# A change to a kernel

A Trainium2 kernel in Tile for eight cores. Each change is traced through the code before it is run; then its result is given, and at the end why.

## The inputs

From the reference program:

~~~python
kernel_name = 'mk_adaln_d1_jaxref_r8_e8062f'
~~~

The reference program's inputs, by name, type and shape, before any split over the cores:

~~~text
L0_attn_src: bfloat16 [4, 1024, 128]
L0_attn_ln1_g: bfloat16 [128]
L0_attn_ln1_b: bfloat16 [128]
L0_attn_ln2_g: bfloat16 [128]
L0_attn_ln2_b: bfloat16 [128]
L0_attn_W1: bfloat16 [128, 512]
L0_attn_b1: bfloat16 [512]
L0_attn_W2: bfloat16 [512, 128]
L0_attn_b2: bfloat16 [128]
L0_ffn_gate_w: bfloat16 [8, 128]
L0_ffn_w1: bfloat16 [8, 512, 128]
L0_ffn_b1: bfloat16 [8, 512]
L0_ffn_w2: bfloat16 [8, 128, 512]
L0_ffn_b2: bfloat16 [8, 128]
L0_ffn_sw1: bfloat16 [512, 128]
L0_ffn_sb1: bfloat16 [512]
L0_ffn_sw2: bfloat16 [128, 512]
L0_ffn_sb2: bfloat16 [128]
L0_c: bfloat16 [4, 128]
L0_wmod: bfloat16 [128, 768]
~~~

## The kernel

This version passes the check below.

~~~python
import numpy as np
import ml_dtypes
from concourse import bass, mybir
from concourse.libnrt import (
    PhysicalAddress,
    get_dma_mask_from_physical,
    logical_to_physical_core_id,
)
BF = mybir.dt.bfloat16
F32 = mybir.dt.float32
I32 = mybir.dt.int32
ACT = mybir.ActivationFunctionType
OP = mybir.AluOpType
AX = mybir.AxisListType
ET = mybir.EngineType
def input_shard_spec():
    return {
        "L0_attn_src": (("core_a", "core_b"), None, None),
        "L0_c": (("core_a", "core_b"), None),
    }
def _consts():
    ident = np.eye(128, dtype=np.float32)
    a = np.arange(128)[:, None]
    b = np.arange(64)[None, :]
    band = ((b <= a) & (a <= b + 64)).astype(np.float32)
    perm = np.zeros((2, 128, 128), np.float32)
    nsum = np.zeros((2, 128, 128), np.float32)
    for t in range(2):
        for gg in range(2):
            for r in range(32):
                perm[t, 32 * (2 * t + gg) + r, 64 * gg + r] = 1.0
            for i in range(4):
                head = 4 * (2 * t + gg) + i
                nsum[t, 8 * head : 8 * head + 8, 64 * gg + 32 + i] = -1.0
    mean = np.eye(128, dtype=np.float32)
    mean[127, :] = -1.0
    mean[:, 127] = 0.0
    wide = np.concatenate([ident, band, -1.0e30 * (1.0 - band), perm[0], perm[1], nsum[0], nsum[1], mean], axis=1)
    r = np.arange(128)
    cols = np.zeros((128, 12), np.float32)
    for gg in range(2):
        for i in range(4):
            q = r - 64 * gg
            cols[:, 4 * gg + i] = ((q >= 8 * i) & (q < 8 * i + 8)) | (q == 32 + i)
    q = r % 64
    cols[:, 8] = q < 32
    cols[:, 9] = (q >= 32) & (q < 36)
    cols[:, 10] = r < 127
    cols[:, 11] = r == 127
    par = np.zeros((2, 128, 10), np.float32)
    for h in range(2):
        t = 64 * np.arange(8)[None, :] + np.arange(128)[:, None]
        ok = (t >= 32) & (t < 544)
        if h == 1:
            ok |= t < 32
        else:
            ok |= t >= 544
        par[h, :, :8] = ok
        par[h, :, 8] = h
        par[h, :, 9] = 1 - h
    wide = np.concatenate([wide.astype(ml_dtypes.bfloat16), cols.view(ml_dtypes.bfloat16)], axis=1)
    return wide, par.reshape(256, 10)
def kernel(tc, ins, outs):
    nc = tc.nc
    V, S, G, T, Y = nc.vector, nc.scalar, nc.gpsimd, nc.tensor, nc.sync
    out = outs[0]
    wide_np, par_np = _consts()
    wide_d = nc.inline_tensor(wide_np, name="k_wide")
    par_d = nc.inline_tensor(par_np, name="k_par")
    x = ins["L0_attn_src"].rearrange("b s d -> (b s) d")
    pid = V.partition_id()
    hb = pid % 2
    with (
        tc.sbuf_pool(name="sb", bufs=1) as sb,
        tc.psum_pool(name="ps", bufs=1) as ps,
    ):
        BUFS = {"big": 2, "hd": 2, "o": 1, "y": 1, "tp0": 1, "tp1": 1}
        def bank(shape, tag, dt=F32):
            return ps.tile(shape, dt, name="ps_" + tag, tag=tag, bufs=BUFS[tag])
        def tp_tile(h, shape):
            return bank(shape, "tp%d" % h, BF)
        xm = sb.tile([128, 4, 128], BF, name="xm")
        xa = sb.tile([128, 8, 128], BF, name="xa")
        xh = sb.tile([64, 128], BF, name="xh")
        par2 = sb.tile([128, 2, 10], F32, name="par2")
        par = sb.tile([128, 10], F32, name="par")
        wide = sb.tile([128, 920], BF, name="wide")
        kc = sb.tile([128, 10], F32, name="kc")
        onec = sb.tile([128, 1], BF, name="onec")
        SEL = sb.tile([128, 2, 2, 128], BF, name="SEL")
        ccol = sb.tile([128, 1], BF, name="ccol")
        wmod = sb.tile([128, 768], BF, name="wmod")
        rst = sb.tile([14, 128], BF, name="rst")
        bflat = sb.tile([1, 9, 512], BF, name="bflat")
        e127 = sb.tile([1, 128], BF, name="e127")
        b2a = sb.tile([9, 128], BF, name="b2a")
        b2r = sb.tile([1, 128], BF, name="b2r")
        g2b = sb.tile([128, 2, 128], BF, name="g2b")
        W1 = sb.tile([128, 512], BF, name="W1")
        W2 = sb.tile([128, 4, 128], BF, name="W2")
        w1T = sb.tile([128, 9, 512], BF, name="w1T")
        w2T = sb.tile([128, 4, 9, 128], BF, name="w2T")
        every = sb.tile([128, 7, 2, 2, 128], BF, name="every")
        G.memset(kc[:, 0:1], float(np.exp(-1.0)))
        G.memset(kc[:, 1:2], 1e-5)
        G.memset(kc[:, 2:4], -0.5)
        for k, v in enumerate((1.0, 0.0, 1.0, 0.0, 1.44, 0.09)):
            G.memset(kc[:, 4 + k : 5 + k], v)
        G.memset(onec[:], 1.0)
        G.memset(e127[:], 0.0)
        G.memset(e127[:, 127:128], 1.0)
        G.memset(SEL[:], 0.0)
        S.preload_act_table_set("natural_log_exp_and_others")
        def row(name):
            return ins[name].rearrange("(a d) -> a d", a=1)
        Y.dma_start(out=xa[:], in_=x.rearrange("(i p) d -> p i d", p=128))
        Y.dma_start(out=xh[:], in_=x[480:544, :])
        Y.dma_start(out=par2[:], in_=par_d.rearrange("(h p) n -> p h n", h=2))
        S.dma_start(out=ccol[:], in_=ins["L0_c"].rearrange("a (p o) -> p (a o)", o=1))
        S.dma_start(out=wmod[:], in_=ins["L0_wmod"][:, :])
        S.dma_start(out=wide[:], in_=wide_d[:, :])
        def load_w1(lo, hi):
            src = ins["L0_ffn_sw1"][:, :] if lo == 8 else ins["L0_ffn_w1"][lo:hi].rearrange("e f d -> (e f) d")
            Y.dma_start_transpose(out=w1T[:, lo:hi, :].rearrange("p e f -> p (e f)").unsqueeze(1), in_=src)
        def load_w2(lo, hi):
            src = ins["L0_ffn_sw2"][:, :] if lo == 8 else ins["L0_ffn_w2"][lo:hi].rearrange("e d f -> (e d) f")
            Y.dma_start_transpose(out=w2T[:, :, lo:hi, :].rearrange("p c e d -> p c (e d)"), in_=src)
        load_w1(8, 9)
        Y.dma_start(out=bflat[:, 8, :], in_=row("L0_ffn_sb1"))
        Y.dma_start(out=bflat[:, 0:8, :], in_=ins["L0_ffn_b1"].rearrange("(a e) f -> a e f", a=1))
        load_w1(0, 2)
        load_w2(8, 9)
        Y.dma_start(out=g2b[:, 0, :], in_=ins["L0_attn_ln2_g"][:].partition_broadcast(128))
        Y.dma_start(out=g2b[:, 1, :], in_=ins["L0_attn_ln2_b"][:].partition_broadcast(128))
        Y.dma_start(out=b2a[0:8, :], in_=ins["L0_ffn_b2"][:, :])
        Y.dma_start(out=b2a[8:9, :], in_=row("L0_ffn_sb2"))
        Y.dma_start(out=b2r[:], in_=row("L0_attn_b2"))
        Y.dma_start(out=rst[0:1, :], in_=row("L0_attn_ln1_g"))
        Y.dma_start(out=rst[1:2, :], in_=row("L0_attn_ln1_b"))
        Y.dma_start(out=rst[2:10, :], in_=ins["L0_ffn_gate_w"][:, :])
        Y.dma_start(out=rst[10:14, :], in_=ins["L0_attn_b1"].rearrange("(c p) -> c p", p=128))
        Y.dma_start(out=W1[:], in_=ins["L0_attn_W1"][:, :])
        Y.dma_start(out=W2[:], in_=ins["L0_attn_W2"].rearrange("(c p) d -> p c d", p=128))
        load_w2(0, 2)
        load_w1(2, 8)
        load_w2(2, 8)
        cols = wide[:, 896:920].bitcast(F32)
        mean = wide[:, 768:896]
        ident = wide[:, 0:128]
        band = wide[:, 128:192]
        negb = wide[:, 192:256]
        perm = [wide[:, 256:384], wide[:, 384:512]]
        nsum = [wide[:, 512:640], wide[:, 640:768]]
        def rstd(out_, var):
            S.activation(out=out_, in_=var, func=ACT.Ln, bias=kc[0 : out_.shape[0], 1:2])
            S.activation(out=out_, in_=out_, func=ACT.Exp, scale=-0.5)
        def stats(mv, src, name):
            p = src.shape[0]
            st = sb.tile([128, 6], F32, name=name)
            V.bn_stats(out=st[0:p, :], in_=src)
            V.bn_aggr(out=mv, in_=st[0:p, :])
        th = sb.tile([128, 1], F32, name="th")
        sil = sb.tile([128, 3], BF, name="sil")
        mv1 = sb.tile([128, 5, 2], F32, name="mv1")
        rs1 = sb.tile([128, 5], F32, name="rs1")
        nm1 = sb.tile([128, 5], F32, name="nm1")
        st1 = sb.tile([128, 5, 6], F32, name="st1")
        xn = sb.tile([128, 4, 128], BF, name="xn")
        xnh = sb.tile([64, 128], BF, name="xnh")
        cs = sb.tile([128, 4], F32, name="cs")
        halo = sb.tile([128, 2, 2], F32, name="halo")
        lim = sb.tile([128, 2], F32, name="lim")
        okb = sb.tile([128, 2], BF, name="okb")
        oki = sb.tile([1, 1], I32, name="oki")
        hT = [sb.tile([128, 320], BF, name="hT%d" % h) for h in range(2)]
        sq = [sb.tile([128, 256], BF, name="sq%d" % h) for h in range(2)]
        rows = sb.tile([128, 2, 128], F32, name="rows")
        arow = sb.tile([128, 2, 128], F32, name="arow")
        G.tensor_tensor(out=th[:], in0=kc[:, 0:1], in1=ccol[:], op=OP.pow)
        with tc.manual_schedule(engines={ET.DVE, ET.Activation, ET.PE}):
            V.memset(mv1[:, 4, :], 1.0)
            V.tensor_copy(out=xm[:], in_=xa[:, bass.ds(hb * 4, 4), :])
            V.bn_stats(out=st1[:, 0, :], in_=xm[:, 0, :])
            V.bn_stats(out=st1[:, 1, :], in_=xm[:, 1, :])
            V.tensor_scalar(out=th[:], in0=th[:], scalar1=1.0, scalar2=None, op0=OP.add)
            V.bn_stats(out=st1[0:64, 4, :], in_=xh[:])
            V.reciprocal(out=th[:], in_=th[:])
            V.bn_stats(out=st1[:, 2, :], in_=xm[:, 2, :])
            V.tensor_tensor(out=sil[:, 0:1], in0=ccol[:], in1=th[:], op=OP.mult)
            V.tensor_tensor(out=th[:], in0=ccol[:], in1=th[:], op=OP.mult)
            V.bn_stats(out=st1[:, 3, :], in_=xm[:, 3, :])
            V.tensor_tensor(out=th[:], in0=th[:], in1=sil[:, 0:1], op=OP.subtract)
            V.bn_aggr(out=mv1[:, 0, :], in_=st1[:, 0, :])
            V.bn_aggr(out=mv1[:, 1, :], in_=st1[:, 1, :])
            V.tensor_copy(out=sil[:, 1:2], in_=th[:])
            V.bn_aggr(out=mv1[0:64, 4, :], in_=st1[0:64, 4, :])
            V.bn_aggr(out=mv1[:, 2, :], in_=st1[:, 2, :])
            V.tensor_tensor(out=sil[:, 2:3], in0=th[:], in1=sil[:, 1:2], op=OP.subtract)
            V.bn_aggr(out=mv1[:, 3, :], in_=st1[:, 3, :])
            rstd(rs1[:], mv1[:, :, 1])
            modp = bank([128, 4], "o")
            for k, src in enumerate((1, 0, 4, 3)):
                for q in range(3):
                    T.matmul(modp[:, k : k + 1], lhsT=wmod[:, 128 * src : 128 * src + 128], rhs=sil[:, q : q + 1], start=(q == 0), stop=(q == 2))
            V.tensor_copy(out=par[:], in_=par2[:, bass.ds(hb, 1), :].rearrange("p a n -> p (a n)"))
            V.scalar_tensor_tensor(out=nm1[:], in0=mv1[:, :, 0], scalar=-1.0, in1=rs1[:], op0=OP.mult, op1=OP.mult)
            V.tensor_scalar(out=xn[:, 0, :], in0=xm[:, 0, :], scalar1=mv1[:, 0, 0:1], scalar2=rs1[:, 0:1], op0=OP.subtract, op1=OP.mult)
            V.tensor_scalar(out=xn[:, 1, :], in0=xm[:, 1, :], scalar1=mv1[:, 1, 0:1], scalar2=rs1[:, 1:2], op0=OP.subtract, op1=OP.mult)
            for i in (2, 3):
                S.activation(out=xn[:, i, :], in_=xm[:, i, :], func=ACT.Identity, scale=rs1[:, i : i + 1], bias=nm1[:, i : i + 1])
            V.tensor_tensor(out=cs[:], in0=modp[:], in1=kc[:, 4:8], op=OP.add)
            V.tensor_scalar(out=xnh[:], in0=xh[:], scalar1=mv1[0:64, 4, 0:1], scalar2=rs1[0:64, 4:5], op0=OP.subtract, op1=OP.mult)
            V.tensor_tensor(out=lim[:], in0=cs[:, 0:2], in1=cs[:, 0:2], op=OP.mult)
            V.tensor_tensor(out=okb[:], in0=lim[:], in1=kc[:, 8:10], op=OP.is_le)
            Mx = sb.tile([128, 128], BF, name="Mx")
            G.tensor_scalar(out=Mx[:], in0=mean, scalar1=cs[:, 2:3], scalar2=None, op0=OP.mult)
            G.tensor_copy(out=Mx[:, 127:128], in_=cs[:, 3:4])
            for s_ in range(2):
                V.tensor_scalar(out=halo[:, s_, :], in0=cs[:, 0:2], scalar1=par[:, 8 + s_ : 9 + s_], scalar2=None, op0=OP.mult)
            okp = bank([1, 1], "y")
            tp = tp_tile(0, [128, 576])
            tph = tp[:, 512:576]
            for i in range(2):
                T.transpose(tp[:, 128 * i : 128 * i + 128], xn[:, i, :], ident)
            T.transpose(tph, xnh[:], wide[0:64, 0:64])
            T.transpose(tp[:, 256:384], xn[:, 2, :], ident)
            T.matmul(okp[:], lhsT=okb[:, 0:1], rhs=onec[:], start=True, stop=False)
            T.matmul(okp[:], lhsT=okb[:, 1:2], rhs=onec[:], start=False, stop=True)
            T.transpose(tp[:, 384:512], xn[:, 3, :], ident)
            tphs = tph[:, bass.ds(32 - hb * 32, 32)]
            V.tensor_copy(out=oki[:], in_=okp[:])
            V.tensor_scalar(out=hT[0][:, 32:320], in0=tp[:, 0:288], scalar1=cs[:, 0:1], scalar2=cs[:, 1:2], op0=OP.mult, op1=OP.add)
            V.tensor_scalar(out=hT[0][:, 0:32], in0=tphs, scalar1=halo[:, 0, 0:1], scalar2=halo[:, 0, 1:2], op0=OP.mult, op1=OP.add)
            V.tensor_tensor(out=sq[0][:], in0=hT[0][:, 32:288], in1=hT[0][:, 32:288], op=OP.mult)
            S.activation(out=sq[1][:], in_=tp[:, 256:512], func=ACT.Square, scale=cs[:, 0:1], bias=cs[:, 1:2])
            S.activation(out=hT[1][:, 0:288], in_=tp[:, 224:512], func=ACT.Identity, scale=cs[:, 0:1], bias=cs[:, 1:2])
            ops0 = [bank([128, 320], "big") for _ in range(2)]
            for t in range(2):
                T.matmul(ops0[t][:], lhsT=perm[t], rhs=hT[0][:], start=True, stop=False)
        def fold(e, tag, eng):
            wp = bank([128, 512], tag)
            T.matmul(wp[:], lhsT=Mx[:], rhs=w1T[:, e, :], start=True, stop=False)
            T.matmul(wp[:], lhsT=e127[:], rhs=bflat[:, e, :], start=False, stop=True)
            eng(out=w1T[:, e, :], in_=wp[:])
        okr = nc.values_load(oki[0:1, 0:1], engines=[ET.PE, ET.DVE, ET.Pool], min_val=0, max_val=256)
        with tc.If(okr < 256):
            hm = sb.tile([128, 16], F32, name="hm")
            V.tensor_reduce(out=hm[:], in_=ident.rearrange("p (h d) -> p h d", d=8), axis=AX.X, op=OP.add)
            neg = sb.tile([128, 192], F32, name="neg")
            G.memset(neg[:], 0.0)
            G.affine_select(out=neg[:], in_=neg[:], pattern=[[1, 192]], compare_op=OP.is_ge, fill=-3.0e38, base=0, channel_multiplier=-1)
            G.affine_select(out=neg[:], in_=neg[:], pattern=[[-1, 192]], compare_op=OP.is_ge, fill=-3.0e38, base=64, channel_multiplier=1)
            for h in range(2):
                for i in range(2):
                    mx = sb.tile([128, 16], F32, name="mx", tag="mx", bufs=2)
                    for hd in range(16):
                        hq = sb.tile([128, 128], BF, name="hq", tag="hq", bufs=2)
                        V.tensor_scalar(out=hq[:], in0=hT[h][:, 32 + 128 * i : 160 + 128 * i], scalar1=hm[:, hd : hd + 1], scalar2=None, op0=OP.mult)
                        sc = bank([128, 192], "hd")
                        T.matmul(sc[:], lhsT=hq[:], rhs=hT[h][:, 128 * i : 128 * i + 192], start=True, stop=True)
                        sm = sb.tile([128, 192], F32, name="sm", tag="sm", bufs=2)
                        V.tensor_tensor(out=sm[:], in0=sc[:], in1=neg[:], op=OP.add)
                        V.tensor_reduce(out=mx[:, hd : hd + 1], in_=sm[:], axis=AX.X, op=OP.max)
                    mf = sb.tile([128, 16, 8], BF, name="mf", tag="mf", bufs=2)
                    V.memset(mf[:], 0.0)
                    V.tensor_copy(out=mf[:, :, 0], in_=mx[:])
                    mt = tp_tile(1, [128, 128])
                    T.transpose(mt[:], mf[:].rearrange("p h d -> p (h d)"), ident)
                    V.tensor_copy(out=sq[h][:, 128 * i : 128 * i + 128], in_=mt[:])
        V.tensor_scalar(out=hT[1][:, 288:320], in0=tphs, scalar1=halo[:, 1, 0:1], scalar2=halo[:, 1, 1:2], op0=OP.mult, op1=OP.add)
        rowp = bank([128, 2, 128], "hd")
        for k, src in enumerate((2, 5)):
            for q in range(3):
                T.matmul(rowp[:, k, :], lhsT=sil[:, q : q + 1].to_broadcast([128, 128]), rhs=wmod[:, 128 * src : 128 * src + 128], start=(q == 0), stop=(q == 2))
        S.copy(out=rows[:], in_=rowp[:])
        S.activation(out=arow[:], in_=rowp[:], func=ACT.Abs)
        g1 = sb.tile([128, 2, 128], F32, name="g1")
        gbr = sb.tile([128, 128], BF, name="gbr")
        G.tensor_scalar(out=arow[:], in0=arow[:], scalar1=0.25, scalar2=None, op0=OP.max)
        G.tensor_scalar(out=g1[:], in0=rows[:], scalar1=0.0, scalar2=2.0, op0=OP.is_ge, op1=OP.mult)
        G.tensor_scalar(out=g1[:], in0=g1[:], scalar1=-1.0, scalar2=None, op0=OP.add)
        G.tensor_tensor(out=g1[:], in0=g1[:], in1=arow[:], op=OP.mult)
        G.tensor_copy(out=gbr[:], in_=g1[:, 1, :])
        for w in range(2):
            for hp in range(2):
                G.tensor_copy(out=SEL[64 * hp : 64 * hp + 64, w, hp, 64 * w : 64 * w + 64], in_=wide[64 * hp : 64 * hp + 64, 64 * hp : 64 * hp + 64])
        Grow = sb.tile([128, 128], BF, name="Grow")
        Brow = sb.tile([128, 128], F32, name="Brow")
        G.tensor_tensor(out=Grow[:], in0=g1[:, 0, :], in1=g2b[:, 0, :], op=OP.mult)
        G.tensor_tensor(out=Brow[:], in0=g1[:, 0, :], in1=g2b[:, 1, :], op=OP.mult)
        xB = sb.tile([128, 4, 128], F32, name="xB")
        G.tensor_tensor(out=xB[:], in0=xm[:], in1=Brow[:].unsqueeze(1).to_broadcast([128, 4, 128]), op=OP.add)
        G.tensor_tensor(out=b2a[:], in0=b2a[:], in1=g1[0:9, 1, :], op=OP.mult)
        ones = sb.tile([1, 128], BF, name="ones")
        G.memset(ones[:], 1.0)
        order = [0, 8, 1, 2, 3, 4, 5, 6, 7]
        for e in (8, 0, 1, 2, 3, 4, 5, 6, 7):
            G.tensor_tensor(out=w2T[:, :, e, :], in0=w2T[:, :, e, :], in1=gbr[:].unsqueeze(1).to_broadcast([128, 4, 128]), op=OP.mult)
        mv2 = [sb.tile([128, 2, 2], F32, name="mv2%d" % h) for h in range(2)]
        def operands(h):
            KA = sb.tile([128, 2, 320], BF, name="KA%d" % h)
            QR = sb.tile([128, 2, 256], BF, name="QR%d" % h)
            QX = sb.tile([128, 2, 8, 256], BF, name="QX%d" % h)
            VW = sb.tile([128, 4, 16, 9], BF, name="VW%d" % h)
            for t in range(2):
                if h == 0:
                    big = ops0[t]
                else:
                    big = bank([128, 320], "big")
                    T.matmul(big[:], lhsT=perm[t], rhs=hT[h][:], start=True, stop=False)
                T.matmul(big[:, 32:288], lhsT=nsum[t], rhs=sq[h][:], start=False, stop=True)
                (S.copy if h == 0 else V.tensor_copy)(out=QR[:, t, :], in_=big[:, 32:288])
                S.activation(out=KA[:, t, :], in_=big[:], func=ACT.Identity, scale=cols[:, 8:9], bias=cols[:, 9:10])
            for i in range(8):
                if h == 0 and i >= 6:
                    S.activation(out=QX[:, :, i, :], in_=QR[:], func=ACT.Identity, scale=cols[:, i : i + 1])
                else:
                    V.tensor_scalar(out=QX[:, :, i, :], in0=QR[:], scalar1=cols[:, i : i + 1], scalar2=None, op0=OP.mult)
            tpv = tp_tile(h, [128, 4, 128])
            for j in range(4):
                T.transpose(tpv[:, j, :], hT[h][:, 64 * j : 64 * j + 128], ident)
            V.tensor_copy(out=VW[:, :, :, 0:8], in_=tpv[:].rearrange("p j (h d) -> p j h d", d=8))
            G.tensor_copy(out=VW[:, :, :, 8], in_=par[:, 4 * h : 4 * h + 4].unsqueeze(2).to_broadcast([128, 4, 16]))
            return KA, QX, VW
        def window(h, j, KA, QX, VW, oT):
            for t in range(2):
                big = bank([128, 8, 64], "big")
                T.matmul(big[:], lhsT=KA[:, t, 64 * j : 64 * j + 128], rhs=QX[:, t, :, 64 * j : 64 * j + 64], start=True, stop=(h == 1 and t == 1))
                P2 = sb.tile([128, 8, 64], BF, name="P2", tag="P2", bufs=6)
                if h == 0 or t == 0:
                    T.matmul(big[:], lhsT=ident, rhs=negb.unsqueeze(1).to_broadcast([128, 8, 64]), start=False, stop=True)
                    S.activation(out=P2[:], in_=big[:], func=ACT.Exp)
                else:
                    P = sb.tile([128, 8, 64], BF, name="P", tag="P", bufs=3)
                    S.activation(out=P[:], in_=big[:], func=ACT.Exp)
                    V.tensor_tensor(out=P2[:], in0=P[:], in1=band.unsqueeze(1).to_broadcast([128, 8, 64]), op=OP.mult)
                for i in range(4):
                    pr = 4 * t + i
                    T.matmul(
                        oT[:, j % 2, pr, :],
                        lhsT=P2[:, 2 * i : 2 * i + 2, :].rearrange("p a q -> p (a q)"),
                        rhs=VW[:, j, 2 * pr : 2 * pr + 2, :].rearrange("p a d -> p (a d)"),
                        start=True, stop=True,
                    )
        def merge(h, ti, oT, y1):
            rden = sb.tile([128, 2, 8, 2], F32, name="rden%d%d" % (h, ti))
            att = sb.tile([128, 2, 8, 2, 8], BF, name="att%d%d" % (h, ti))
            o5 = oT[:].rearrange("p w a (b d) -> p w a b d", d=9)
            V.reciprocal(out=rden[:], in_=o5[:, :, :, :, 8])
            for w in range(2):
                V.tensor_tensor(out=att[:, w], in0=o5[:, w, :, :, 0:8], in1=rden[:, w].unsqueeze(3).to_broadcast([128, 8, 2, 8]), op=OP.mult)
            T.matmul(y1[:, ti, :], lhsT=hT[h][:, 32 + 128 * ti : 160 + 128 * ti], rhs=ident, start=True, stop=False)
            for hp in range(2):
                dst = y1[:, ti, :].rearrange("p (a b d) -> p a b d", b=2, d=8)[:, :, hp, :]
                for w in range(2):
                    T.matmul(dst, lhsT=SEL[:, w, hp, :], rhs=att[:, w, :, hp, :], start=False, stop=(w == 1 and hp == 1))
            stats(mv2[h][:, ti, :], y1[:, ti, :], "st2%d%d" % (h, ti))
        def rstd2(out_, mv, name):
            if name.endswith("0"):
                return rstd(out_, mv[:, :, 1])
            ve = sb.tile([128, 2], F32, name=name)
            G.tensor_scalar(out=ve[:], in0=mv[:, :, 1], scalar1=1e-5, scalar2=None, op0=OP.add)
            G.tensor_tensor(out=out_, in0=ve[:], in1=kc[:, 2:4], op=OP.pow)
        acc = [sb.tile([128, 2, 128], F32, name="acc%d" % h) for h in range(2)]
        xT = [sb.tile([128, 256], BF, name="xT%d" % h) for h in range(2)]
        h4T = [sb.tile([128, 256], BF, name="h4T%d" % h) for h in range(2)]
        def chain(h, y1):
            rs2 = sb.tile([128, 2], F32, name="rs2%d" % h)
            rstd2(rs2[:], mv2[h], "ve2%d" % h)
            xn2 = sb.tile([128, 2, 128], BF, name="xn2%d" % h)
            tp2 = tp_tile(h, [128, 2, 128])
            for i in range(2):
                V.tensor_scalar(out=xn2[:, i, :], in0=y1[:, i, :], scalar1=mv2[h][:, i, 0:1], scalar2=rs2[:, i : i + 1], op0=OP.subtract, op1=OP.mult)
                T.transpose(tp2[:, i, :], xn2[:, i, :], ident)
            x1T = sb.tile([128, 256], BF, name="x1T%d" % h)
            V.tensor_scalar(out=x1T[:], in0=tp2[:].rearrange("p i n -> p (i n)"), scalar1=RT[:, 0:1], scalar2=RT[:, 1:2], op0=OP.mult, op1=OP.add)
            f1 = sb.tile([128, 4, 256], BF, name="f1%d" % h)
            for c2 in range(2):
                big = bank([128, 2, 256], "big" if h else "hd")
                for u in range(2):
                    c = 2 * c2 + u
                    T.matmul(big[:, u, :], lhsT=W1[:, 128 * c : 128 * c + 128], rhs=x1T[:], start=True, stop=True)
                    if u:
                        S.activation(out=f1[:, c, :], in_=big[:, u, :], func=ACT.Relu, bias=BT[:, c : c + 1])
                    else:
                        V.tensor_scalar(out=f1[:, c, :], in0=big[:, u, :], scalar1=BT[:, c : c + 1], scalar2=0.0, op0=OP.add, op1=OP.max)
            y2 = bank([128, 2, 128], "big" if h else "y")
            mv3 = sb.tile([128, 2, 2], F32, name="mv3%d" % h)
            rs3 = sb.tile([128, 2], F32, name="rs3%d" % h)
            for i in range(2):
                T.matmul(y2[:, i, :], lhsT=ones[:], rhs=b2r[:], start=True, stop=False)
                T.matmul(y2[:, i, :], lhsT=x1T[:, 128 * i : 128 * i + 128], rhs=ident, start=False, stop=False)
                for c in range(4):
                    T.matmul(y2[:, i, :], lhsT=f1[:, c, 128 * i : 128 * i + 128], rhs=W2[:, c, :], start=False, stop=(c == 3))
                stats(mv3[:, i, :], y2[:, i, :], "st3%d%d" % (h, i))
            rstd2(rs3[:], mv3, "ve3%d" % h)
            yn = sb.tile([128, 2, 128], F32, name="yn%d" % h)
            mv4 = sb.tile([128, 2, 2], F32, name="mv4%d" % h)
            rs4 = sb.tile([128, 2], F32, name="rs4%d" % h)
            for i in range(2):
                V.scalar_tensor_tensor(out=yn[:, i, :], in0=y2[:, i, :], scalar=mv3[:, i, 0:1], in1=Grow[:], op0=OP.subtract, op1=OP.mult)
            for i in range(2):
                V.scalar_tensor_tensor(out=acc[h][:, i, :], in0=yn[:, i, :], scalar=rs3[:, i : i + 1], in1=xB[:, 2 * h + i, :], op0=OP.mult, op1=OP.add)
                stats(mv4[:, i, :], acc[h][:, i, :], "st4%d%d" % (h, i))
            rstd2(rs4[:], mv4, "ve4%d" % h)
            if h == 0:
                dum = sb.tile([128, 2], F32, name="dum")
                S.activation(out=dum[:], in_=rs4[:], func=ACT.Gelu)
            xn4 = sb.tile([128, 2, 128], BF, name="xn4%d" % h)
            tp4 = tp_tile(h, [128, 2, 128])
            for i in range(2):
                V.tensor_scalar(out=xn4[:, i, :], in0=acc[h][:, i, :], scalar1=mv4[:, i, 0:1], scalar2=rs4[:, i : i + 1], op0=OP.subtract, op1=OP.mult)
                T.transpose(tp4[:, i, :], xn4[:, i, :], ident)
            V.tensor_scalar(out=xT[h][:], in0=tp4[:].rearrange("p i n -> p (i n)"), scalar1=cols[:, 10:11], scalar2=cols[:, 11:12], op0=OP.mult, op1=OP.add)
            V.tensor_scalar(out=h4T[h][:], in0=tp4[:].rearrange("p i n -> p (i n)"), scalar1=cs[:, 2:3], scalar2=cs[:, 3:4], op0=OP.mult, op1=OP.add)
        def gate(h):
            gp = bank([128, 2, 8], "tp%d" % h)
            for i in range(2):
                T.matmul(gp[:, i, :], lhsT=h4T[h][:, 128 * i : 128 * i + 128], rhs=gwT[:], start=True, stop=True)
            lg = sb.tile([128, 2, 8], F32, name="lg%d" % h)
            m8 = sb.tile([128, 2, 8], F32, name="m8%d" % h)
            ex = sb.tile([128, 2, 8], F32, name="ex%d" % h)
            en = sb.tile([128, 2, 8], F32, name="en%d" % h)
            den = sb.tile([128, 2], F32, name="den%d" % h)
            lr = sb.tile([128, 2, 8], F32, name="lr%d" % h)
            we = sb.tile([128, 2, 9], F32, name="we%d" % h)
            web = sb.tile([128, 2, 9], BF, name="web%d" % h)
            weT = sb.tile([9, 2, 128], BF, name="weT%d" % h)
            V.tensor_copy(out=lg[:], in_=gp[:])
            for i in range(2):
                V.max(out=m8[:, i, :], in_=lg[:, i, :])
            V.tensor_tensor(out=ex[:], in0=lg[:], in1=m8[:, :, 0:1].to_broadcast([128, 2, 8]), op=OP.subtract)
            S.activation(out=ex[:], in_=ex[:], func=ACT.Tanh, scale=0.5)
            V.tensor_scalar(out=en[:], in0=ex[:], scalar1=-1.0, scalar2=1.0, op0=OP.mult, op1=OP.add)
            V.reciprocal(out=en[:], in_=en[:])
            V.scalar_tensor_tensor(out=ex[:], in0=ex[:], scalar=1.0, in1=en[:], op0=OP.add, op1=OP.mult)
            V.tensor_reduce(out=den[:], in_=ex[:], axis=AX.X, op=OP.add)
            V.reciprocal(out=den[:], in_=den[:])
            V.tensor_tensor(out=ex[:], in0=ex[:], in1=den[:].unsqueeze(2).to_broadcast([128, 2, 8]), op=OP.mult)
            V.memset(m8[:, :, 2:8], 3.0e38)
            for i in range(2):
                V.match_replace(out=lr[:, i, :], in_to_replace=m8[:, i, :], in_values=lg[:, i, :], imm_value=-3.0e38)
            V.tensor_tensor(out=lr[:], in0=lr[:], in1=lg[:], op=OP.not_equal)
            V.memset(we[:, :, 8:9], 1.0)
            V.tensor_tensor(out=we[:, :, 0:8], in0=ex[:], in1=lr[:], op=OP.mult)
            V.tensor_copy(out=web[:], in_=we[:])
            tpw = tp_tile(h, [9, 2, 128])
            for i in range(2):
                T.transpose(tpw[:, i, :], web[:, i, :], ident)
            V.tensor_copy(out=weT[:], in_=tpw[:])
            return we, weT
        ycount = [0]
        hcount = [0]
        def ytag():
            ycount[0] += 1
            return ("y", "o")[ycount[0] % 2]
        def htag(h):
            hcount[0] += h
            return ("hd", "big")[(hcount[0] // 2) % 2]
        def hidden(h, e, hid):
            for c2 in range(2):
                hd = bank([128, 2, 256], htag(h))
                for u in range(2):
                    c = 2 * c2 + u
                    T.matmul(hd[:, u, :], lhsT=w1T[:, e, 128 * c : 128 * c + 128], rhs=xT[h][:], start=True, stop=True)
                S.activation(out=hid[:, 2 * c2 : 2 * c2 + 2, :], in_=hd[:], func=ACT.Gelu)
        def project(h, e, hid, we, weT):
            yp = bank([128, 2, 128], ytag())
            for i in range(2):
                for c in range(4):
                    T.matmul(yp[:, i, :], lhsT=hid[:, c, 128 * i : 128 * i + 128], rhs=w2T[:, c, e, :], start=(c == 0), stop=(c == 3 and e != 8))
                if e == 8:
                    T.matmul(yp[:, i, :], lhsT=weT[:, i, :], rhs=b2a[:], start=False, stop=True)
            if e == 8:
                V.tensor_tensor(out=acc[h][:], in0=yp[:], in1=acc[h][:], op=OP.add)
            else:
                for i in range(2):
                    V.scalar_tensor_tensor(out=acc[h][:, i, :], in0=yp[:, i, :], scalar=we[:, i, e : e + 1], in1=acc[h][:, i, :], op0=OP.mult, op1=OP.add)
        def y1_tile():
            return bank([128, 2, 128], "hd")
        with tc.manual_schedule(engines={ET.DVE}):
            opA = operands(0)
        fold(8, "hd", S.copy)
        fold(0, "hd", S.copy)
        y1A = y1_tile()
        oT = bank([128, 2, 8, 18], "o")
        window(0, 0, *opA, oT)
        window(0, 1, *opA, oT)
        opB = operands(1)
        merge(0, 0, oT, y1A)
        oT = bank([128, 2, 8, 18], "y")
        window(0, 2, *opA, oT)
        window(0, 3, *opA, oT)
        merge(0, 1, oT, y1A)
        tpb = tp_tile(1, [128, 14])
        T.transpose(tpb[:], rst[:], wide[0:14, 0:14])
        RT = sb.tile([128, 2], F32, name="RT")
        BT = sb.tile([128, 4], F32, name="BT")
        gwT = sb.tile([128, 8], BF, name="gwT")
        V.tensor_copy(out=RT[:], in_=tpb[:, 0:2])
        V.tensor_copy(out=gwT[:], in_=tpb[:, 2:10])
        V.tensor_copy(out=BT[:], in_=tpb[:, 10:14])
        for e in (1, 2):
            fold(e, "tp1", V.tensor_copy)
        chain(0, y1A)
        y1B = y1_tile()
        oT = bank([128, 2, 8, 18], "o")
        window(1, 0, *opB, oT)
        window(1, 1, *opB, oT)
        merge(1, 0, oT, y1B)
        oT = bank([128, 2, 8, 18], "o")
        window(1, 2, *opB, oT)
        window(1, 3, *opB, oT)
        merge(1, 1, oT, y1B)
        gA = gate(0)
        for e in (3, 4, 5, 6, 7):
            fold(e, "tp0", V.tensor_copy)
        chain(1, y1B)
        gB = gate(1)
        fin = [sb.tile([128, 2, 128], BF, name="fin%d" % h) for h in range(2)]
        work = [(h, e) for h in range(2) for e in order]
        prev = None
        for h, e in work + [(None, None)]:
            if h is not None:
                hid = sb.tile([128, 4, 256], BF, name="hid", tag="hid", bufs=3)
                hidden(h, e, hid)
            if prev is not None:
                ph, pe, phid = prev
                project(ph, pe, phid, *(gA, gB)[ph])
                if pe == order[-1]:
                    V.tensor_copy(out=fin[ph][:], in_=acc[ph][:])
            prev = (h, e, hid) if h is not None else None
        def dest(r, h):
            return out.rearrange("b (r h i p) d -> p (b r) h i d", r=2, h=2, p=128)[:, r, h, :, :]
        G.tensor_copy(out=every[0:1, 0, 0, 0, 0:2], in_=h4T[0][0:1, 0:2])
        with tc.collective(replica_groups=[list(range(8))], shared_outs=[every[:]], sems=2) as cc:
            for arm in tc.SwitchCoreId([ET.Pool, ET.SP], n=256):
                rank = arm.logical % 8
                par_ = arm.node_id_4 & 1
                base = arm.logical - rank
                phys = [logical_to_physical_core_id(base + r, par_, trn_type="TRN2") for r in range(8)]
                masks = [get_dma_mask_from_physical(phys[r], phys[0]) for r in range(8)]
                root = PhysicalAddress.from_phys(phys[0], node_id=arm.node_id_4)
                if rank == 0:
                    cc.wait_entry_barrier(synchronizes=[every[:]])
                for h in range(2):
                    if rank:
                        cc.remote_dma(
                            every[:, rank - 1, h, :, :], fin[h][:], remote_sem=cc.sems[h],
                            pid=root.pnc, routing_id=root.rid, dma_engine_mask=masks[rank],
                        )
                    else:
                        inc = sum(bin(m).count("1") for m in masks[1:])
                        cc.wait_inc(cc.sems[h], inc, acquire=[every[:]])
                        Y.dma_start(out=dest(0, h), in_=fin[h][:])
                        for r in range(1, 8):
                            Y.dma_start(out=dest(r, h), in_=every[:, r - 1, h, :, :])
~~~

## The check

Each version is built for the chip and then run in the instruction-level simulator with its race detector on. The run must end, and the outputs must be finite and agree with the reference within bounds. A version can fail by a data race, a semaphore race, a deadlock, NaN or inf, wrong values, a read of memory that it has not written, or a refusal by the build. The simulator fills memory that was never written with NaN and refuses most reads of bytes that still belong to an earlier tile. Tile gives a tile its slot at its first write; tiles of one tag take their slots in the order in which the code first writes them, while other ready work may be reordered; a deadlock over slots is found when the kernel is built.

## Change 1, to the kernel above

~~~diff
--- before.py
+++ after.py
@@ -241,6 +241,8 @@
             wp = bank([128, 512], tag)
             T.matmul(wp[:], lhsT=Mx[:], rhs=w1T[:, e, :], start=True, stop=False)
             T.matmul(wp[:], lhsT=e127[:], rhs=bflat[:, e, :], start=False, stop=True)
+            if eng is None:
+                return wp
             eng(out=w1T[:, e, :], in_=wp[:])
         okr = nc.values_load(oki[0:1, 0:1], engines=[ET.PE, ET.DVE, ET.Pool], min_val=0, max_val=256)
         with tc.If(okr < 256):
@@ -267,88 +269,59 @@
                     mt = tp_tile(1, [128, 128])
                     T.transpose(mt[:], mf[:].rearrange("p h d -> p (h d)"), ident)
                     V.tensor_copy(out=sq[h][:, 128 * i : 128 * i + 128], in_=mt[:])
-        V.tensor_scalar(out=hT[1][:, 288:320], in0=tphs, scalar1=halo[:, 1, 0:1], scalar2=halo[:, 1, 1:2], op0=OP.mult, op1=OP.add)
-        rowp = bank([128, 2, 128], "hd")
-        for k, src in enumerate((2, 5)):
-            for q in range(3):
-                T.matmul(rowp[:, k, :], lhsT=sil[:, q : q + 1].to_broadcast([128, 128]), rhs=wmod[:, 128 * src : 128 * src + 128], start=(q == 0), stop=(q == 2))
-        S.copy(out=rows[:], in_=rowp[:])
-        S.activation(out=arow[:], in_=rowp[:], func=ACT.Abs)
-        g1 = sb.tile([128, 2, 128], F32, name="g1")
-        gbr = sb.tile([128, 128], BF, name="gbr")
-        G.tensor_scalar(out=arow[:], in0=arow[:], scalar1=0.25, scalar2=None, op0=OP.max)
-        G.tensor_scalar(out=g1[:], in0=rows[:], scalar1=0.0, scalar2=2.0, op0=OP.is_ge, op1=OP.mult)
-        G.tensor_scalar(out=g1[:], in0=g1[:], scalar1=-1.0, scalar2=None, op0=OP.add)
-        G.tensor_tensor(out=g1[:], in0=g1[:], in1=arow[:], op=OP.mult)
-        G.tensor_copy(out=gbr[:], in_=g1[:, 1, :])
-        for w in range(2):
-            for hp in range(2):
-                G.tensor_copy(out=SEL[64 * hp : 64 * hp + 64, w, hp, 64 * w : 64 * w + 64], in_=wide[64 * hp : 64 * hp + 64, 64 * hp : 64 * hp + 64])
-        Grow = sb.tile([128, 128], BF, name="Grow")
-        Brow = sb.tile([128, 128], F32, name="Brow")
-        G.tensor_tensor(out=Grow[:], in0=g1[:, 0, :], in1=g2b[:, 0, :], op=OP.mult)
-        G.tensor_tensor(out=Brow[:], in0=g1[:, 0, :], in1=g2b[:, 1, :], op=OP.mult)
-        xB = sb.tile([128, 4, 128], F32, name="xB")
-        G.tensor_tensor(out=xB[:], in0=xm[:], in1=Brow[:].unsqueeze(1).to_broadcast([128, 4, 128]), op=OP.add)
-        G.tensor_tensor(out=b2a[:], in0=b2a[:], in1=g1[0:9, 1, :], op=OP.mult)
-        ones = sb.tile([1, 128], BF, name="ones")
-        G.memset(ones[:], 1.0)
-        order = [0, 8, 1, 2, 3, 4, 5, 6, 7]
-        for e in (8, 0, 1, 2, 3, 4, 5, 6, 7):
-            G.tensor_tensor(out=w2T[:, :, e, :], in0=w2T[:, :, e, :], in1=gbr[:].unsqueeze(1).to_broadcast([128, 4, 128]), op=OP.mult)
         mv2 = [sb.tile([128, 2, 2], F32, name="mv2%d" % h) for h in range(2)]
-        def operands(h):
-            KA = sb.tile([128, 2, 320], BF, name="KA%d" % h)
-            QR = sb.tile([128, 2, 256], BF, name="QR%d" % h)
-            QX = sb.tile([128, 2, 8, 256], BF, name="QX%d" % h)
-            VW = sb.tile([128, 4, 16, 9], BF, name="VW%d" % h)
-            for t in range(2):
-                if h == 0:
-                    big = ops0[t]
-                else:
-                    big = bank([128, 320], "big")
-                    T.matmul(big[:], lhsT=perm[t], rhs=hT[h][:], start=True, stop=False)
-                T.matmul(big[:, 32:288], lhsT=nsum[t], rhs=sq[h][:], start=False, stop=True)
-                (S.copy if h == 0 else V.tensor_copy)(out=QR[:, t, :], in_=big[:, 32:288])
-                S.activation(out=KA[:, t, :], in_=big[:], func=ACT.Identity, scale=cols[:, 8:9], bias=cols[:, 9:10])
-            for i in range(8):
-                if h == 0 and i >= 6:
-                    S.activation(out=QX[:, :, i, :], in_=QR[:], func=ACT.Identity, scale=cols[:, i : i + 1])
-                else:
-                    V.tensor_scalar(out=QX[:, :, i, :], in0=QR[:], scalar1=cols[:, i : i + 1], scalar2=None, op0=OP.mult)
+        KA = [sb.tile([128, 2, 320], BF, name="KA%d" % h) for h in range(2)]
+        QR = [sb.tile([128, 2, 256], BF, name="QR%d" % h) for h in range(2)]
+        QX = [sb.tile([128, 2, 8, 256], BF, name="QX%d" % h) for h in range(2)]
+        VW = [sb.tile([128, 4, 16, 9], BF, name="VW%d" % h) for h in range(2)]
+        def keys(h, t, src):
+            S.activation(out=KA[h][:, t, :], in_=src[:], func=ACT.Identity, scale=cols[:, 8:9], bias=cols[:, 9:10])
+        def expand(h, i):
+            if h == 0 and i == 7:
+                S.activation(out=QX[h][:, :, i, :], in_=QR[h][:], func=ACT.Identity, scale=cols[:, i : i + 1])
+            else:
+                V.tensor_scalar(out=QX[h][:, :, i, :], in0=QR[h][:], scalar1=cols[:, i : i + 1], scalar2=None, op0=OP.mult)
+        def values_t(h):
             tpv = tp_tile(h, [128, 4, 128])
             for j in range(4):
                 T.transpose(tpv[:, j, :], hT[h][:, 64 * j : 64 * j + 128], ident)
-            V.tensor_copy(out=VW[:, :, :, 0:8], in_=tpv[:].rearrange("p j (h d) -> p j h d", d=8))
-            G.tensor_copy(out=VW[:, :, :, 8], in_=par[:, 4 * h : 4 * h + 4].unsqueeze(2).to_broadcast([128, 4, 16]))
-            return KA, QX, VW
-        def window(h, j, KA, QX, VW, oT):
-            for t in range(2):
-                big = bank([128, 8, 64], "big")
-                T.matmul(big[:], lhsT=KA[:, t, 64 * j : 64 * j + 128], rhs=QX[:, t, :, 64 * j : 64 * j + 64], start=True, stop=(h == 1 and t == 1))
-                P2 = sb.tile([128, 8, 64], BF, name="P2", tag="P2", bufs=6)
-                if h == 0 or t == 0:
-                    T.matmul(big[:], lhsT=ident, rhs=negb.unsqueeze(1).to_broadcast([128, 8, 64]), start=False, stop=True)
-                    S.activation(out=P2[:], in_=big[:], func=ACT.Exp)
-                else:
-                    P = sb.tile([128, 8, 64], BF, name="P", tag="P", bufs=3)
-                    S.activation(out=P[:], in_=big[:], func=ACT.Exp)
-                    V.tensor_tensor(out=P2[:], in0=P[:], in1=band.unsqueeze(1).to_broadcast([128, 8, 64]), op=OP.mult)
-                for i in range(4):
-                    pr = 4 * t + i
-                    T.matmul(
-                        oT[:, j % 2, pr, :],
-                        lhsT=P2[:, 2 * i : 2 * i + 2, :].rearrange("p a q -> p (a q)"),
-                        rhs=VW[:, j, 2 * pr : 2 * pr + 2, :].rearrange("p a d -> p (a d)"),
-                        start=True, stop=True,
-                    )
-        def merge(h, ti, oT, y1):
+            return tpv
+        def values(h, tpv):
+            V.tensor_copy(out=VW[h][:, :, :, 0:8], in_=tpv[:].rearrange("p j (h d) -> p j h d", d=8))
+            G.tensor_copy(out=VW[h][:, :, :, 8], in_=par[:, 4 * h : 4 * h + 4].unsqueeze(2).to_broadcast([128, 4, 16]))
+        def score(h, u):
+            j, t = divmod(u, 2)
+            big = bank([128, 8, 64], "big")
+            pe_mask = h == 0 or t == 0
+            T.matmul(big[:], lhsT=KA[h][:, t, 64 * j : 64 * j + 128], rhs=QX[h][:, t, :, 64 * j : 64 * j + 64], start=True, stop=not pe_mask)
+            P2 = sb.tile([128, 8, 64], BF, name="P2", tag="P2", bufs=6)
+            if pe_mask:
+                T.matmul(big[:], lhsT=ident, rhs=negb.unsqueeze(1).to_broadcast([128, 8, 64]), start=False, stop=True)
+                S.activation(out=P2[:], in_=big[:], func=ACT.Exp)
+            else:
+                P = sb.tile([128, 8, 64], BF, name="P", tag="P", bufs=3)
+                S.activation(out=P[:], in_=big[:], func=ACT.Exp)
+                V.tensor_tensor(out=P2[:], in0=P[:], in1=band.unsqueeze(1).to_broadcast([128, 8, 64]), op=OP.mult)
+            return P2
+        def weigh(h, u, P2, oT):
+            j, t = divmod(u, 2)
+            for i in range(4):
+                pr = 4 * t + i
+                T.matmul(
+                    oT[:, j % 2, pr, :],
+                    lhsT=P2[:, 2 * i : 2 * i + 2, :].rearrange("p a q -> p (a q)"),
+                    rhs=VW[h][:, j, 2 * pr : 2 * pr + 2, :].rearrange("p a d -> p (a d)"),
+                    start=True, stop=True,
+                )
+        def normalise(h, ti, oT):
             rden = sb.tile([128, 2, 8, 2], F32, name="rden%d%d" % (h, ti))
             att = sb.tile([128, 2, 8, 2, 8], BF, name="att%d%d" % (h, ti))
             o5 = oT[:].rearrange("p w a (b d) -> p w a b d", d=9)
             V.reciprocal(out=rden[:], in_=o5[:, :, :, :, 8])
             for w in range(2):
                 V.tensor_tensor(out=att[:, w], in0=o5[:, w, :, :, 0:8], in1=rden[:, w].unsqueeze(3).to_broadcast([128, 8, 2, 8]), op=OP.mult)
+            return att
+        def merge(h, ti, att, y1):
             T.matmul(y1[:, ti, :], lhsT=hT[h][:, 32 + 128 * ti : 160 + 128 * ti], rhs=ident, start=True, stop=False)
             for hp in range(2):
                 dst = y1[:, ti, :].rearrange("p (a b d) -> p a b d", b=2, d=8)[:, :, hp, :]
@@ -478,40 +451,105 @@
                     V.scalar_tensor_tensor(out=acc[h][:, i, :], in0=yp[:, i, :], scalar=we[:, i, e : e + 1], in1=acc[h][:, i, :], op0=OP.mult, op1=OP.add)
         def y1_tile():
             return bank([128, 2, 128], "hd")
-        with tc.manual_schedule(engines={ET.DVE}):
-            opA = operands(0)
-        fold(8, "hd", S.copy)
-        fold(0, "hd", S.copy)
-        y1A = y1_tile()
-        oT = bank([128, 2, 8, 18], "o")
-        window(0, 0, *opA, oT)
-        window(0, 1, *opA, oT)
-        opB = operands(1)
-        merge(0, 0, oT, y1A)
-        oT = bank([128, 2, 8, 18], "y")
-        window(0, 2, *opA, oT)
-        window(0, 3, *opA, oT)
-        merge(0, 1, oT, y1A)
-        tpb = tp_tile(1, [128, 14])
-        T.transpose(tpb[:], rst[:], wide[0:14, 0:14])
-        RT = sb.tile([128, 2], F32, name="RT")
-        BT = sb.tile([128, 4], F32, name="BT")
-        gwT = sb.tile([128, 8], BF, name="gwT")
-        V.tensor_copy(out=RT[:], in_=tpb[:, 0:2])
-        V.tensor_copy(out=gwT[:], in_=tpb[:, 2:10])
-        V.tensor_copy(out=BT[:], in_=tpb[:, 10:14])
+        with tc.manual_schedule(engines={ET.DVE, ET.Activation, ET.PE}):
+            for t in range(2):
+                T.matmul(ops0[t][:, 32:288], lhsT=nsum[t], rhs=sq[0][:], start=False, stop=True)
+            for t in range(2):
+                S.copy(out=QR[0][:, t, :], in_=ops0[t][:, 32:288])
+            tpvA = values_t(0)
+            rowp = bank([128, 2, 128], "y")
+            for k, src in enumerate((2, 5)):
+                for q in range(3):
+                    T.matmul(rowp[:, k, :], lhsT=sil[:, q : q + 1].to_broadcast([128, 128]), rhs=wmod[:, 128 * src : 128 * src + 128], start=(q == 0), stop=(q == 2))
+            for t in range(2):
+                keys(0, t, ops0[t])
+            for i in range(8):
+                expand(0, i)
+            S.copy(out=rows[:], in_=rowp[:])
+            S.activation(out=arow[:], in_=rowp[:], func=ACT.Abs)
+            g1 = sb.tile([128, 2, 128], F32, name="g1")
+            gbr = sb.tile([128, 128], BF, name="gbr")
+            G.tensor_scalar(out=arow[:], in0=arow[:], scalar1=0.25, scalar2=None, op0=OP.max)
+            G.tensor_scalar(out=g1[:], in0=rows[:], scalar1=0.0, scalar2=2.0, op0=OP.is_ge, op1=OP.mult)
+            G.tensor_scalar(out=g1[:], in0=g1[:], scalar1=-1.0, scalar2=None, op0=OP.add)
+            G.tensor_tensor(out=g1[:], in0=g1[:], in1=arow[:], op=OP.mult)
+            G.tensor_copy(out=gbr[:], in_=g1[:, 1, :])
+            for w in range(2):
+                for hp in range(2):
+                    G.tensor_copy(out=SEL[64 * hp : 64 * hp + 64, w, hp, 64 * w : 64 * w + 64], in_=wide[64 * hp : 64 * hp + 64, 64 * hp : 64 * hp + 64])
+            Grow = sb.tile([128, 128], BF, name="Grow")
+            Brow = sb.tile([128, 128], F32, name="Brow")
+            G.tensor_tensor(out=Grow[:], in0=g1[:, 0, :], in1=g2b[:, 0, :], op=OP.mult)
+            G.tensor_tensor(out=Brow[:], in0=g1[:, 0, :], in1=g2b[:, 1, :], op=OP.mult)
+            xB = sb.tile([128, 4, 128], F32, name="xB")
+            G.tensor_tensor(out=xB[:], in0=xm[:], in1=Brow[:].unsqueeze(1).to_broadcast([128, 4, 128]), op=OP.add)
+            G.tensor_tensor(out=b2a[:], in0=b2a[:], in1=g1[0:9, 1, :], op=OP.mult)
+            ones = sb.tile([1, 128], BF, name="ones")
+            G.memset(ones[:], 1.0)
+            order = [0, 8, 1, 2, 3, 4, 5, 6, 7]
+            for e in (8, 0, 1, 2, 3, 4, 5, 6, 7):
+                G.tensor_tensor(out=w2T[:, :, e, :], in0=w2T[:, :, e, :], in1=gbr[:].unsqueeze(1).to_broadcast([128, 4, 128]), op=OP.mult)
+            values(0, tpvA)
+            w8 = fold(8, "hd", None)
+            w0 = fold(0, "hd", None)
+            p = {}
+            p[0] = score(0, 0)
+            V.tensor_copy(out=w1T[:, 8, :], in_=w8[:])
+            V.tensor_copy(out=w1T[:, 0, :], in_=w0[:])
+            V.tensor_scalar(out=hT[1][:, 288:320], in0=tphs, scalar1=halo[:, 1, 0:1], scalar2=halo[:, 1, 1:2], op0=OP.mult, op1=OP.add)
+            p[1] = score(0, 1)
+            ops1 = []
+            for t in range(2):
+                ops1.append(bank([128, 320], "hd"))
+                T.matmul(ops1[t][:], lhsT=perm[t], rhs=hT[1][:], start=True, stop=False)
+                T.matmul(ops1[t][:, 32:288], lhsT=nsum[t], rhs=sq[1][:], start=False, stop=True)
+                V.tensor_copy(out=QR[1][:, t, :], in_=ops1[t][:, 32:288])
+            p[2] = score(0, 2)
+            oT0 = bank([128, 2, 8, 18], "o")
+            weigh(0, 0, p[0], oT0)
+            keys(1, 0, ops1[0])
+            p[3] = score(0, 3)
+            weigh(0, 1, p[1], oT0)
+            for i in range(4):
+                expand(1, i)
+            p[4] = score(0, 4)
+            weigh(0, 2, p[2], oT0)
+            tpvB = values_t(1)
+            keys(1, 1, ops1[1])
+            p[5] = score(0, 5)
+            weigh(0, 3, p[3], oT0)
+            att0 = normalise(0, 0, oT0)
+            p[6] = score(0, 6)
+            oT1 = bank([128, 2, 8, 18], "y")
+            weigh(0, 4, p[4], oT1)
+            for i in range(4, 8):
+                expand(1, i)
+            p[7] = score(0, 7)
+            weigh(0, 5, p[5], oT1)
+            y1A = y1_tile()
+            merge(0, 0, att0, y1A)
+            weigh(0, 6, p[6], oT1)
+            weigh(0, 7, p[7], oT1)
+            att1 = normalise(0, 1, oT1)
+            merge(0, 1, att1, y1A)
+            values(1, tpvB)
+            tpb = tp_tile(1, [128, 14])
+            T.transpose(tpb[:], rst[:], wide[0:14, 0:14])
+            RT = sb.tile([128, 2], F32, name="RT")
+            BT = sb.tile([128, 4], F32, name="BT")
+            gwT = sb.tile([128, 8], BF, name="gwT")
+            V.tensor_copy(out=RT[:], in_=tpb[:, 0:2])
+            V.tensor_copy(out=gwT[:], in_=tpb[:, 2:10])
+            V.tensor_copy(out=BT[:], in_=tpb[:, 10:14])
         for e in (1, 2):
             fold(e, "tp1", V.tensor_copy)
         chain(0, y1A)
         y1B = y1_tile()
-        oT = bank([128, 2, 8, 18], "o")
-        window(1, 0, *opB, oT)
-        window(1, 1, *opB, oT)
-        merge(1, 0, oT, y1B)
-        oT = bank([128, 2, 8, 18], "o")
-        window(1, 2, *opB, oT)
-        window(1, 3, *opB, oT)
-        merge(1, 1, oT, y1B)
+        for ti in range(2):
+            oT = bank([128, 2, 8, 18], "o")
+            for u in range(4 * ti, 4 * ti + 4):
+                weigh(1, u, score(1, u), oT)
+            merge(1, ti, normalise(1, ti, oT), y1B)
         gA = gate(0)
         for e in (3, 4, 5, 6, 7):
             fold(e, "tp0", V.tensor_copy)
~~~

### Trace

1. The hunks in order.
 - `fold`: a new early return, `if eng is None: return wp`. It hands back the PSUM tile without the copy.
 - After the `If`, the following are removed: the `hT[1][:, 288:320]` write from `tphs`, `rowp` (tag "hd"), and the g1/gbr/SEL/Grow/Brow/xB/b2a/w2T work.
 - `operands`, `window` and `merge` are split into `keys`, `expand`, `values_t`, `values`, `score`, `weigh`, `normalise` and `merge`. KA, QR, QX and VW become per-half lists.
 - The main sequence becomes one `manual_schedule` over DVE, Activation and PE. It contains `rowp` (now tag "y"), `tpvA` (tp0), `w8`/`w0` (hd), the moved `hT[1]` write, `ops1` (hd), scores (big), `oT0` (o), `oT1` (y), `tpvB` and `tpb` (tp1), and `y1A` (hd).
 - The second-half windows become a loop over `weigh(1, u, score(1, u), oT)`.

2. `fold` with `None`. The two matmuls into `wp` are unchanged, and the copies return as `V.tensor_copy(out=w1T[:, 8, :], in_=w8[:])` and the same for `w0`. Both "hd" slots are held by w8 and w0 until those copies. Each tile is 512 fp32 per partition, exactly one 2 KiB bank. VectorE may read PSUM and write bf16 to SBUF, so this is legal.

3. Tag "big", 2 slots. `ops0[0]` and `ops0[1]` hold both, from the first manual block. Their last readers are the `S.copy` into QR[0] and `keys(0, t, ops0[t])`, all on ACT before the first Exp. `score(0, 0)` and `score(0, 1)` then take the slots, and each later score waits for an Exp that ACT issues earlier in its order. PE order also has `perm` and `nsum` on ops0 before this. No cycle here.

4. Tag "hd". w8, w0, ops1[0], ops1[1], y1A are first written in that order. ops1[0] needs the w8 copy, which sits on DVE before the `hT[1]` write that the `perm` matmul needs. y1A needs ops1[0] freed; its readers are the QR[1] copy and `keys(1, 0, ops1[0])`, both issued earlier. The order is consistent within this tag.

5. Tag "tp0" has one slot: `"tp0": 1`. Its first tile is `tp = tp_tile(0, [128, 576])`, 1152 bytes per partition, so one bank. `tph = tp[:, 512:576]` and `tphs = tph[:, bass.ds(32 - hb * 32, 32)]` are views of that same tile. The accessors of `tp` are:
 - five transposes;
 - the two hT[0] writes on DVE;
 - the Square and Identity activations on ACT;
 - the `hT[1][:, 288:320]` write, `in0=tphs`, on DVE.
 In the old order this last read stood before `operands(0)`, hence before the next tp0 tile.

6. In the new order the next tp0 tile is `tpvA = values_t(0)`, with `tpv = tp_tile(h, [128, 4, 128])` and h = 0. Its first write is `T.transpose(tpv[:, 0, :], hT[0][:, 0:128], ident)`. The remaining `tphs` read now stands much later, after `p[0] = score(0, 0)` and the two w1T copies. Can that read be issued before tpvA needs the slot? The tag has one slot, and the release of `tp` depends on all its accessors, so the tpvA transposes wait for the `tphs` read.

7. The `tphs` read is on DVE, and DVE is in `manual_schedule(engines={ET.DVE, ET.Activation, ET.PE})`, so it keeps program order. The DVE instructions before it, from the top of the block:
 - `expand(0, i)` for i = 0..6 (i = 7 goes to ACT);
 - `values(0, tpvA)`, that is `V.tensor_copy(out=VW[0][:, :, :, 0:8], in_=tpv[:]...)`;
 - the w8 copy and the w0 copy;
 - then the `hT[1][:, 288:320]` write.
 `values(0, tpvA)` reads what the four tpvA transposes write.

8. The cycle is therefore:
 - tpvA's first transpose waits for the slot of `tp`;
 - that slot waits for the DVE read of `tphs`;
 - that read stands behind `values(0, tpvA)` in DVE order;
 - `values(0, tpvA)` waits for the tpvA transposes.
 There is a second loop through PE. PE's order has the tpvA transposes ahead of `fold(8, "hd", None)`, and DVE's w8 copy, also ahead of the `tphs` read, needs that fold. Neither loop depends on data or timing.

9. Could another slot break it? The tag has one buffer and tpvA may not use a different tag. Could the old tile be dropped early, turning this into a read of another tile's bytes? The release waits for every accessor, so the slot is never handed over and that read is never reached. A hang is the form this takes.

10. Remaining places, briefly. The `If` body reads `hT[1][:, 128:320]` before columns 288:320 are written, but that write followed the `If` in the old order too, so the change does not alter it. `P2` has 6 buffers: p[6] reuses p[0]'s after `weigh(0, 0)`, and p[7] reuses p[1]'s after `weigh(0, 1)`. `rowp` on "y" follows `okp`, whose reader is the earlier `oki` copy; `oT1` follows rowp, which the two ACT instructions release. `tpb` on tp1 follows `values(1, tpvB)` on DVE, which PE can wait for. `VW` column 8 comes from `par` on GpSimd, SBUF to SBUF, as the Trainium skill requires, since that engine cannot reach PSUM.

11. Weighing: the only fault found is the single tp0 slot. It is certain on every schedule, since DVE and PE are both held to program order, and it arises while slots are assigned, before any value is computed. The forecast is a deadlock, found when the kernel is built.

Verdict before the run: it deadlocks (chance of passing: 3 in 100).

### Result

The version deadlocked.

~~~text
concourse.bass_interp.DeadlockException: Deadlock detected!
Tile ps_tp0_775 (needed by I-776, InstMatmult from kernel.py::287) is waiting for a slot of tag 'tp0' of pool 'ps' (bufs=1); all of that tag's slots are held by ps_tp0_235.
If the tiles on a line above must be live at the same time, raise bufs= for their tag or give some of them another tag.
Core 0, ins I-777, InstMatmult from kernel.py::287 deadlocked waiting for instruction I-776, InstMatmult from kernel.py::287 to start in instruction I-777
Core 0, ins I-778, InstMatmult from kernel.py::287 deadlocked waiting for instruction I-777, InstMatmult from kernel.py::287 to start in instruction I-778
Core 0, ins I-781, InstMatmult from kernel.py::463 deadlocked waiting for instruction I-779, InstMatmult from kernel.py::287 to start in instruction I-781
Core 0, ins I-782, InstMatmult from kernel.py::463 deadlocked waiting for instruction I-781, InstMatmult from kernel.py::463 to start in instruction I-782
Core 0, ins I-783, InstMatmult from kernel.py::463 deadlocked waiting for instruction I-782, InstMatmult from kernel.py::463 to start in instruction I-783
Core 0, ins I-784, InstMatmult from kernel.py::463 deadlocked waiting for instruction I-783, InstMatmult from kernels/tile_own_7
~~~

## Trying a fix

Steps 6 to 8 already found this fault. The first message line confirms it: `ps_tp0_775` is `tpvA`, its first writer I-776 is the transpose at line 287, and the single `tp0` slot is held by `ps_tp0_235`, the old `tp`, whose `tphs` read stands too late on DVE.

~~~diff
--- before.py
+++ after.py
@@ -453,4 +453,5 @@
             return bank([128, 2, 128], "hd")
         with tc.manual_schedule(engines={ET.DVE, ET.Activation, ET.PE}):
+            V.tensor_scalar(out=hT[1][:, 288:320], in0=tphs, scalar1=halo[:, 1, 0:1], scalar2=halo[:, 1, 1:2], op0=OP.mult, op1=OP.add)
             for t in range(2):
                 T.matmul(ops0[t][:, 32:288], lhsT=nsum[t], rhs=sq[0][:], start=False, stop=True)
@@ -497,5 +498,4 @@
             V.tensor_copy(out=w1T[:, 8, :], in_=w8[:])
             V.tensor_copy(out=w1T[:, 0, :], in_=w0[:])
-            V.tensor_scalar(out=hT[1][:, 288:320], in0=tphs, scalar1=halo[:, 1, 0:1], scalar2=halo[:, 1, 1:2], op0=OP.mult, op1=OP.add)
             p[1] = score(0, 1)
             ops1 = []
~~~

The `tphs` read becomes the first DVE instruction of the block and needs nothing that waits for `tpvA`, so `tp` can be released and `tpvA` can take its slot. No tile, bank or byte is added. The `hd`, `big`, `y`, `o` and `tp1` handovers follow the fixed engine orders without a cycle. A fault that the build never reached, in the reordered attention block, remains the main risk, and a small one. Chance of passing: 90 in 100.

The patched version passed the check.

The run confirms that the patched version builds and passes the simulator's check; it was not run on a chip. The patch cures the fault by position alone: what it gives up is the late place of the `tphs` read, so the `expand(0, i)` work on DVE now stands behind it. One reading needs correcting: "The first message line confirms it". That line says only "Deadlock detected!"; the tile names stand on the second.

## Why change 1 failed

The deciding rule is that a slot is freed only after all accessors of its tile, views such as `tphs` included. It is the pool's rule, which the message fits but does not state; the single buffer, `"tp0": 1`, comes from the code. That the holder is `tp` follows from the code too, as the only earlier tile of the tag. In the earlier kernel the `tphs` read stood before `operands(0)`, so it preceded the next tile of the tag.

On a chip. The build stops while the instructions are being ordered, so no program exists and nothing reaches a chip.

The trace in hindsight. The forecast was right. Steps 6 to 8 decided it, and step 8's second loop through `fold(8, "hd", None)` also holds by the code. The part of the message printed here does not name the DVE read, which follows from the code. Steps 2 to 4 and 10 found no fault elsewhere, and the patched version, in which only the place of the `tphs` read differs, passed the check. That bears those steps out for the run in the simulator. It does not vouch for inputs that enter the `If` body, which reads columns 288 to 319 of `hT[1]` before they are written, as step 10 notes; neither the change nor the patch alters that.

To carry over. When a change moves a read of a pool tile under a fixed engine order, check whether that read now waits, on its own engine or through another, for anything that needs the tile which is to take the slot. With a single buffer that is the next tile of the tag.
